# Start-up order of the node pass: table preparation moved into the first block's step, and the second block's load issued after the table loads

A Trainium2 kernel in raw Bass, reviewed for correctness before it was run.

## The reference

~~~python
import numpy as np
import jax
import jax.numpy as jnp
def _softmax(x, axis=-1):
    return jax.nn.softmax(x, axis=axis)
def _gelu(x):
    return jax.nn.gelu(x, approximate=True)
def _silu(x):
    return jax.nn.silu(x)
def _sigmoid(x):
    return jax.nn.sigmoid(x)
def _layernorm(x, axis=-1, eps=1e-05):
    m = jnp.mean(x, axis=axis, keepdims=True)
    v = jnp.var(x, axis=axis, keepdims=True)
    return (x - m) / jnp.sqrt(v + eps)
def _scatter_add(tgt, idx, src, axis=0):
    return tgt.at[idx].add(src)
def _segment_sum(src, seg, n):
    return jax.ops.segment_sum(src, seg, n)
kernel_name = 'mk_gnn_preln_d1_gnn_r64_8986c4'
def setup_inputs(seed: int=0):
    np.random.seed(seed)
    _w = jnp.asarray
    def _rec_inputs():
        import jax
        import jax.numpy as jnp
        _gk = jax.random.key(seed)
        x = -8.776e-05 + 1 * jax.random.normal(jax.random.fold_in(_gk, 1), (50000, 128), jnp.float32)
        src = jax.random.randint(jax.random.fold_in(_gk, 2), (25000,), 0, 50000, jnp.int32)
        dst = jax.random.randint(jax.random.fold_in(_gk, 3), (25000,), 0, 50000, jnp.int32)
        _o = jnp.argsort(dst, stable=True)
        src = src[_o]
        dst = dst[_o]
        edge_type_4 = jax.random.randint(jax.random.fold_in(_gk, 12), (25000,), 0, 4, jnp.int32)
        node_type_3 = jax.random.randint(jax.random.fold_in(_gk, 13), (50000,), 0, 3, jnp.int32)
        return (x, src, dst, edge_type_4, node_type_3)
    x, src, dst, edge_type_4, node_type_3 = _rec_inputs()
    def _L0_gnn_setup():
        import jax, jax.numpy as jnp
        import numpy as np
        import math
        N, E, D, T, R, H = (625, 10000, 128, 3, 4, 8)
        DK = D // H
        def _hgt_forward(node_inp, node_type, edge_index, edge_type, Wk, bk, Wq, bq, Wv, bv, Wa, ba, rel_pri, rel_att, rel_msg, skip, ln_g, ln_b):
            n = node_inp.shape[0]
            out_dim = Wk.shape[2]
            n_heads, d_k = (rel_att.shape[1], rel_att.shape[2])
            sqrt_dk = math.sqrt(d_k)
            rng = jnp.arange(n)
            def type_proj(W, b):
                all_t = jnp.einsum('ni,tio->tno', node_inp, W) + b[:, None, :]
                return all_t[node_type, rng]
            k = type_proj(Wk, bk)
            q = type_proj(Wq, bq)
            v = type_proj(Wv, bv)
            src, dst = (edge_index[0], edge_index[1])
            q_e = q[dst].reshape(-1, n_heads, d_k)
            k_e = k[src].reshape(-1, n_heads, d_k)
            v_e = v[src].reshape(-1, n_heads, d_k)
            k_rot = jnp.zeros_like(k_e)
            msg = jnp.zeros_like(v_e)
            n_rel = rel_att.shape[0]
            for r in range(n_rel):
                m = (edge_type == r)[:, None, None]
                k_rot = k_rot + jnp.where(m, jnp.einsum('ehd,hdf->ehf', k_e, rel_att[r]), 0.0)
                msg = msg + jnp.where(m, jnp.einsum('ehd,hdf->ehf', v_e, rel_msg[r]), 0.0)
            att = (q_e * k_rot).sum(-1) * rel_pri[edge_type] / sqrt_dk
            seg_max = jax.ops.segment_max(att, dst, num_segments=n)
            seg_max = jnp.where(jnp.isfinite(seg_max), seg_max, 0.0)
            ex = jnp.exp(att - seg_max[dst])
            denom = jax.ops.segment_sum(ex, dst, num_segments=n)[dst] + 1e-16
            alpha = ex / denom
            out_e = (msg * alpha[:, :, None]).reshape(-1, out_dim)
            aggr = jax.ops.segment_sum(out_e, dst, num_segments=n)
            h = jax.nn.gelu(aggr, approximate=False)
            trans_all = jnp.einsum('no,top->tnp', h, Wa) + ba[:, None, :]
            trans = trans_all[node_type, rng]
            a = jax.nn.sigmoid(skip)[node_type][:, None]
            res = trans * a + node_inp * (1.0 - a)
            mu = res.mean(-1, keepdims=True)
            var = ((res - mu) ** 2).mean(-1, keepdims=True)
            normed = (res - mu) * jax.lax.rsqrt(var + 1e-05)
            return normed * ln_g[node_type] + ln_b[node_type]
        key = jax.random.key(seed)
        ks = jax.random.split(key, 16)
        glorot = lambda k, shape, fan: jax.random.normal(k, shape, jnp.float32) * math.sqrt(2.0 / fan)
        inp = {'node_inp': jax.random.normal(ks[0], (N, D), jnp.float32), 'node_type': jax.random.randint(ks[1], (N,), 0, T), 'edge_index': jax.random.randint(ks[2], (2, E), 0, N), 'edge_type': jax.random.randint(ks[3], (E,), 0, R), 'Wk': glorot(ks[4], (T, D, D), 2 * D), 'bk': jnp.zeros((T, D), jnp.float32), 'Wq': glorot(ks[5], (T, D, D), 2 * D), 'bq': jnp.zeros((T, D), jnp.float32), 'Wv': glorot(ks[6], (T, D, D), 2 * D), 'bv': jnp.zeros((T, D), jnp.float32), 'Wa': glorot(ks[7], (T, D, D), 2 * D), 'ba': jnp.zeros((T, D), jnp.float32), 'rel_pri': jnp.ones((R, H), jnp.float32), 'rel_att': glorot(ks[8], (R, H, DK, DK), 2 * DK), 'rel_msg': glorot(ks[9], (R, H, DK, DK), 2 * DK), 'skip': jnp.ones((T,), jnp.float32), 'ln_g': jnp.ones((T, D), jnp.float32), 'ln_b': jnp.zeros((T, D), jnp.float32)}
        return inp
    _L0_gnn_all = _L0_gnn_setup()
    _L0_gnn_in = {k: v for k, v in _L0_gnn_all.items() if k in ('Wk', 'bk', 'Wq', 'bq', 'Wv', 'bv', 'Wa', 'ba', 'rel_pri', 'rel_att', 'rel_msg', 'skip', 'ln_g', 'ln_b')}
    del _L0_gnn_all
    return {'x': x, 'src': src, 'dst': dst, 'edge_type_4': edge_type_4, 'node_type_3': node_type_3, 'L0_gnn_Wk': _L0_gnn_in['Wk'], 'L0_gnn_bk': _L0_gnn_in['bk'], 'L0_gnn_Wq': _L0_gnn_in['Wq'], 'L0_gnn_bq': _L0_gnn_in['bq'], 'L0_gnn_Wv': _L0_gnn_in['Wv'], 'L0_gnn_bv': _L0_gnn_in['bv'], 'L0_gnn_Wa': _L0_gnn_in['Wa'], 'L0_gnn_ba': _L0_gnn_in['ba'], 'L0_gnn_rel_pri': _L0_gnn_in['rel_pri'], 'L0_gnn_rel_att': _L0_gnn_in['rel_att'], 'L0_gnn_rel_msg': _L0_gnn_in['rel_msg'], 'L0_gnn_skip': _L0_gnn_in['skip'], 'L0_gnn_ln_g': _L0_gnn_in['ln_g'], 'L0_gnn_ln_b': _L0_gnn_in['ln_b']}
def reference(x, src, dst, edge_type_4, node_type_3, L0_gnn_Wk, L0_gnn_bk, L0_gnn_Wq, L0_gnn_bq, L0_gnn_Wv, L0_gnn_bv, L0_gnn_Wa, L0_gnn_ba, L0_gnn_rel_pri, L0_gnn_rel_att, L0_gnn_rel_msg, L0_gnn_skip, L0_gnn_ln_g, L0_gnn_ln_b):
    import jax
    import jax.numpy as jnp
    def _L0_gnn_ref(node_inp, node_type, edge_index, edge_type, Wk, bk, Wq, bq, Wv, bv, Wa, ba, rel_pri, rel_att, rel_msg, skip, ln_g, ln_b):
        import jax, jax.numpy as jnp
        import numpy as np
        import math
        N, E, D, T, R, H = (625, 10000, 128, 3, 4, 8)
        DK = D // H
        def _hgt_forward(node_inp, node_type, edge_index, edge_type, Wk, bk, Wq, bq, Wv, bv, Wa, ba, rel_pri, rel_att, rel_msg, skip, ln_g, ln_b):
            n = node_inp.shape[0]
            out_dim = Wk.shape[2]
            n_heads, d_k = (rel_att.shape[1], rel_att.shape[2])
            sqrt_dk = math.sqrt(d_k)
            rng = jnp.arange(n)
            def type_proj(W, b):
                all_t = jnp.einsum('ni,tio->tno', node_inp, W) + b[:, None, :]
                return all_t[node_type, rng]
            k = type_proj(Wk, bk)
            q = type_proj(Wq, bq)
            v = type_proj(Wv, bv)
            src, dst = (edge_index[0], edge_index[1])
            q_e = q[dst].reshape(-1, n_heads, d_k)
            k_e = k[src].reshape(-1, n_heads, d_k)
            v_e = v[src].reshape(-1, n_heads, d_k)
            k_rot = jnp.zeros_like(k_e)
            msg = jnp.zeros_like(v_e)
            n_rel = rel_att.shape[0]
            for r in range(n_rel):
                m = (edge_type == r)[:, None, None]
                k_rot = k_rot + jnp.where(m, jnp.einsum('ehd,hdf->ehf', k_e, rel_att[r]), 0.0)
                msg = msg + jnp.where(m, jnp.einsum('ehd,hdf->ehf', v_e, rel_msg[r]), 0.0)
            att = (q_e * k_rot).sum(-1) * rel_pri[edge_type] / sqrt_dk
            seg_max = jax.ops.segment_max(att, dst, num_segments=n)
            seg_max = jnp.where(jnp.isfinite(seg_max), seg_max, 0.0)
            ex = jnp.exp(att - seg_max[dst])
            denom = jax.ops.segment_sum(ex, dst, num_segments=n)[dst] + 1e-16
            alpha = ex / denom
            out_e = (msg * alpha[:, :, None]).reshape(-1, out_dim)
            aggr = jax.ops.segment_sum(out_e, dst, num_segments=n)
            h = jax.nn.gelu(aggr, approximate=False)
            trans_all = jnp.einsum('no,top->tnp', h, Wa) + ba[:, None, :]
            trans = trans_all[node_type, rng]
            a = jax.nn.sigmoid(skip)[node_type][:, None]
            res = trans * a + node_inp * (1.0 - a)
            mu = res.mean(-1, keepdims=True)
            var = ((res - mu) ** 2).mean(-1, keepdims=True)
            normed = (res - mu) * jax.lax.rsqrt(var + 1e-05)
            return normed * ln_g[node_type] + ln_b[node_type]
        return _hgt_forward(node_inp, node_type, edge_index, edge_type, Wk, bk, Wq, bq, Wv, bv, Wa, ba, rel_pri, rel_att, rel_msg, skip, ln_g, ln_b)
    edge_index = jnp.stack([src, dst])
    h = jnp.maximum(_layernorm(x, axis=-1), 0.0)
    x = x + _L0_gnn_ref(h, node_type_3, edge_index, edge_type_4, L0_gnn_Wk, L0_gnn_bk, L0_gnn_Wq, L0_gnn_bq, L0_gnn_Wv, L0_gnn_bv, L0_gnn_Wa, L0_gnn_ba, L0_gnn_rel_pri, L0_gnn_rel_att, L0_gnn_rel_msg, L0_gnn_skip, L0_gnn_ln_g, L0_gnn_ln_b)
    return x
_drawn_inputs = setup_inputs
def setup_inputs(seed=0):
    import zlib
    import numpy as np
    out = dict(_drawn_inputs(seed))
    spreads = {'L0_gnn_bk': (0.0, 0.8),
     'L0_gnn_bq': (0.0, 0.8),
     'L0_gnn_bv': (0.0, 0.1),
     'L0_gnn_ba': (0.0, 0.1),
     'L0_gnn_rel_pri': (1.0, 0.6),
     'L0_gnn_skip': (1.0, 0.2),
     'L0_gnn_ln_g': (1.0, 0.2),
     'L0_gnn_ln_b': (0.0, 0.1)}
    factors = {}
    for name, (base, spread) in spreads.items():
        noise = np.random.default_rng([zlib.crc32(name.encode()), seed]).standard_normal(out[name].shape)
        drawn = base * np.exp(spread * noise) if base else spread * noise
        out[name] = jnp.asarray(drawn.astype(out[name].dtype))
    for name, factor in factors.items():
        out[name] = (out[name] * factor).astype(out[name].dtype)
    return out
~~~

## The kernel before

This version passed the check below.

Parts that the change does not touch are left out, as marked.

~~~python
import math
import concourse.bass as bass
from concourse import mybir
from contextlib import ExitStack
F32 = mybir.dt.float32
BF16 = mybir.dt.bfloat16
I32 = mybir.dt.int32
ALU = mybir.AluOpType
ACT = mybir.ActivationFunctionType
P = 128
G = 4
W = P * G
LN_EPS = 1e-05
DEN_EPS = 1e-16
FAR = 1e30
EXP_LN_SET = 6
SKIP_ROW = 1 << 16
PARTS = 3
class Step:
    def __init__(self, first, ring, trip=0):
        self.first, self.ring, self.trip = first, ring, trip
        self.c = first + ring * trip
        self.slot = first % ring
        self.round = first // ring + trip
    def back(self, k):
        return Step(self.first - k, self.ring, self.trip)
def gnn_layer(nc, x, src, dst, etype, ntype, Wk, bk, Wq, bq, Wv, bv, Wa, ba,
              rel_pri, rel_att, rel_msg, skip, ln_g, ln_b, table, out):
    N, D = x.shape
    E = src.shape[0]
    T = Wk.shape[0]
    R, H, DK, _ = rel_att.shape
    ROW = table.shape[1]
    TAB = PARTS * T
    assert D == P and H * DK == D
    X0 = 8
    XC = slice(X0, X0 + D)
    C_RSTD, C_BIAS, C_RSTD_KEEP, C_BIAS_KEEP = range(X0 + D, X0 + D + 4)
    assert TAB <= 2 * X0 and C_BIAS_KEEP < ROW
    NG = 2 * G
    TURN = NG * TAB
    NW = P * NG
    NB = -(-N // NW)
    NC = -(-E // W)
    NT = NC * G
    E_LAST = E - (NC - 1) * W
    LO = min(NT, P)
    HI = NT - LO
    FULL = E // P
    REST = E - FULL * P
    RING = 4
    ctx = ExitStack()
    with ctx:
        def sb(name, shape, dt=F32):
            return ctx.enter_context(nc.sbuf_tensor(name, shape, dt))
        sems = {}
        def sem(name):
            if name not in sems:
                sems[name] = ctx.enter_context(nc.semaphore(name))
# ... lines 60 to 68 left out
        NTAB = 6
        tab = sb("tab", [TAB, NTAB, D])
        tab16 = sb("tab16", [TAB, NTAB, D], BF16)
        part_mask = sb("part_mask", [TAB, PARTS])
        type_of_row = sb("type_of_row", [TAB, P])
        spread_type = sb("spread_type", [TAB, P], BF16)
        gate_row = sb("gate_row", [TAB, 3])
        gate = sb("gate", [P, 4, T])
        minus_half = sb("minus_half", [P, NG])
# ... lines 78 to 101 left out
        hd_keep = carve(1)
        rows = sb("rows", [P, RING * NG * ROW])
        assert (NB - 1) % RING == 0
        rows16 = rows[:].bitcast(BF16)
        xa = rows[:].rearrange("p (s g d) -> p s g d", s=RING, g=NG)
        xa16 = rows16.rearrange("p (s g d) -> p s g d", s=RING, g=NG)
        xs = rows[:, NG * ROW:(NG + 2 * G) * ROW].rearrange("p (s g d) -> p s g d", s=2, g=G)
        xd = rows[:, (NG + 2 * G) * ROW:].rearrange("p (s g d) -> p s g d", s=RING, g=G)
        xs16 = rows16[:, 2 * NG * ROW:2 * (NG + 2 * G) * ROW].rearrange("p (s g d) -> p s g d", s=2, g=G)
        xd16 = rows16[:, 2 * (NG + 2 * G) * ROW:].rearrange("p (s g d) -> p s g d", s=RING, g=G)
        done_rows = sb("done_rows", [P, 2 * NG * D])
        oa = done_rows[:].rearrange("p (s g d) -> p s g d", s=2, g=NG)
        oe = done_rows[:].rearrange("p (s g d) -> p s g d", s=RING, g=G)
        tab_r1, tab_r2 = (done_rows[0:TAB, k * NTAB * D:(k + 1) * NTAB * D].rearrange("p (n d) -> p n d", n=NTAB)
                          for k in range(2))
        nt_all = sb("nt_all", [P, NB * NG], I32)
# ... lines 118 to 124 left out
        hc = sb("hc", [P, 2, NG, D])
        hot_t = sb("hot_t", [TAB, RING, 2, W], BF16)
        nm = sb("nm", [P, NG, D])
        rows_f = nm[:].rearrange("p g d -> p (g d)")[:, 0:6 * P].rearrange("p (a k e) -> p a k e", a=2, k=3)
        tab_hi, tab_mid = (hc[0:TAB, k].rearrange("p g d -> p (g d)")[:, 0:NTAB * D // 2].bitcast(BF16)
                           .rearrange("p (n d) -> p n d", n=NTAB) for k in range(2))
        tab_lo = nm[0:TAB].rearrange("p g d -> p (g d)")[:, 0:NTAB * D // 2].bitcast(BF16)\
            .rearrange("p (n d) -> p n d", n=NTAB)
        icur = sb("icur", [P, 2, 2, G], I32)
        scur = sb("scur", [P, RING, G], I32)
        hs = sb("hs", [P, G, D])
        hd = sb("hd", [P, G, D])
        tyb_s = sb("tyb_s", [P, W], BF16)
        tyb_d = sb("tyb_d", [P, RING, W], BF16)
        etb = sb("etb", [P, 2, W], I32)
        dstb = sb("dstb", [P, 2, W + 1], I32)
        step = sb("step", [P, W], I32)
        cut = sb("cut", [P, 2, W])
        top = sb("top", [P, W + 1])
        run = sb("run", [P, 2, W])
        yge2 = sb("yge2", [P, 2, W])
        psum = [ctx.enter_context(nc.psum_tensor(f"bank{i}", [P, W], F32)) for i in range(8)]
        RES_BANKS = ((psum[0], psum[1]), (psum[4], psum[5]))
        block = ctx.enter_context(nc.Block())
        def after(eng, name, value):
            if not isinstance(value, int) or value > 0:
                eng.wait_ge(sem(name), value)
        def hold(eng, name):
            eng.sem_inc(sem(name), 1)
        W_LOADS = 16 * (4 + 2 + H)
        HEAD = 2 * RING
        def steps(eng, body, n, depth):
            trips = (n - 2 - HEAD) // RING
            for j in range(HEAD):
                body(Step(j, RING))
            with eng.Fori(0, trips) as i:
                for u in range(RING):
                    body(Step(HEAD + u, RING, i))
            for j in range(HEAD + trips * RING, n + depth):
                body(Step(j, RING))
        def node_steps(eng, body):
            steps(eng, body, NB, 2)
        def edge_steps(eng, body):
            steps(eng, body, NC, 3)
        def live(s, k, n):
            return not isinstance(s.c, int) or 0 <= s.c - k < n
        def flat(t):
            return t.rearrange("p g d -> p (g d)")
        TAB_A, TAB_G, TAB_B, TAB_K, TAB_V, TAB_Q = range(NTAB)
        @block.sync
        def _(sp):
            def load_x(base, s):
                sp.dma_start(xa[:, s.slot, :, XC], x[bass.ds(base, NW), :].rearrange("(p j) d -> p j d", j=NG))\
                    .then_inc(sem(f"x_in{s.slot}"), 16)
            sp.dma_start(nt_all[:, (NB - 1) * NG:], ntype[N - NW:N].rearrange("(p j) -> p j", j=NG))\
                .then_inc(sem("types_in"), 16)
            sp.dma_start(nt_all[:, 0:(NB - 1) * NG].rearrange("p (b j) -> p b j", j=NG),
                         ntype[0:(NB - 1) * NW].rearrange("(b p j) -> p b j", p=P, j=NG)).then_inc(sem("types_in"), 16)
            ahead = 2
            for b in range(ahead):
                load_x(b * NW, Step(b, RING))
            sp.dma_start(gate[:, 0, :], skip.rearrange("(a t) -> a t", a=1).to_broadcast([P, T]))\
                .then_inc(sem("gates_in"), 16)
            for part in range(PARTS):
                sp.dma_start(gate_row[part * T:(part + 1) * T, 0:1], skip.rearrange("(t a) -> t a", a=1))\
                    .then_inc(sem("gates_in"), 16)
            for part in range(PARTS):
                for k, v in enumerate((ba, ln_g, ln_b, bk, bv, bq)):
                    sp.dma_start(tab[part * T:(part + 1) * T, k, :], v).then_inc(sem("tab_in"), 16)
            sp.wait_ge(sem("cleared"), 1)
            for k, (v, shift) in enumerate(((src, 0), (dst, 0), (dst, 1))):
                sp.dma_start(rows_i[0:LO, 0, k, :],
                             v[shift:shift + LO * P].rearrange("(t e) -> t e", e=P)).then_inc(sem("index_in"), 16)
                n = FULL - LO if REST or not shift else FULL - LO - 1
                sp.dma_start(rows_i[0:n, 1, k, :],
                             v[shift + LO * P:shift + (LO + n) * P].rearrange("(t e) -> t e", e=P))\
                    .then_inc(sem("index_in"), 16)
                tail = v[shift + (LO + n) * P:E]
                sp.dma_start(rows_i[n:n + 1, 1, k, 0:tail.shape[0]],
                             tail.rearrange("(t e) -> t e", t=1)).then_inc(sem("index_in"), 16)
            w = sem("weights_in")
            for dst_w, src_w in ((wk, Wk), (wq, Wq), (wv, Wv), (wa, Wa)):
                sp.dma_start(dst_w[:, :, :], src_w.rearrange("t i o -> i t o")).then_inc(w, 16)
            for dst_w, src_w in ((att_c, rel_att), (msg_c, rel_msg)):
                sp.dma_start(dst_w[:, :, :], src_w.rearrange("r h d f -> (h d) r f")).then_inc(w, 16)
            for h in range(H):
                sp.dma_start(pri[h * DK:(h + 1) * DK, :],
                             rel_pri[:, h:h + 1].rearrange("r a -> a r").to_broadcast([DK, R]),
                             allow_slow_non_contiguous=True).then_inc(w, 16)
            def store(name, rows_out, sbuf, base, slot):
                sp.dma_start(rows_out[bass.ds(base, NW), :].rearrange("(p j) d -> p j d", j=NG), sbuf)\
                    .then_inc(sem(f"{name}{slot}"), 16)
            def node_body(s):
                if live(s, 0, NB):
                    after(sp, "n_sc1", s.c + 1)
                    after(sp, "n_type", s.c + 1)
                    last = isinstance(s.c, int) and s.c == NB - 1
                    if last:
                        q = s.back(1)
                        sp.wait_ge(sem(f"t_out{q.slot}"), 16 * (q.round + 1))
                    store("t_out", table, xa[:, s.slot], N - NW if last else s.c * NW, s.slot)
                if live(s, -ahead, NB):
                    f = s.back(-ahead)
                    after(sp, "n_xb", 2 * (f.c - RING + 1))
                    after(sp, f"t_out{f.slot}", 16 * f.round)
                    load_x(min(f.c * NW, N - NW) if isinstance(f.c, int) else f.c * NW, f)
                if isinstance(s.c, int) and s.c == NB:
                    for slot in range(RING):
                        sp.wait_ge(sem(f"t_out{slot}"), 16 * len(range(slot, NB, RING)))
                    sp.sem_inc(sem("table_stored"), 1)
                if live(s, 2, NB):
                    p = s.back(2)
                    after(sp, "n_out", 2 * (p.c + 1))
                    last = isinstance(p.c, int) and p.c == NB - 1
                    if last:
                        q = p.back(1)
                        sp.wait_ge(sem(f"o_out{q.slot % 2}"), 16 * len(range(q.slot % 2, q.c + 1, 2)))
                    store("o_out", out, oa[:, p.slot % 2], N - NW if last else p.c * NW, p.slot % 2)
            node_steps(sp, node_body)
            for slot in range(2):
# ... lines 245 to 264 left out
        def _(pool):
            pool.memset(rows_i[:], -1).then_inc(sem("cleared"), 1)
            pool.memset(xa[:, :, :, 0:X0], 0.0)
            pool.memset(xa[:, :, :, C_BIAS_KEEP + 1:ROW], 0.0)
            pool.memset(minus_half[:], -0.5).then_inc(sem("const"), 1)
            pool.memset(den_eps[:], DEN_EPS).then_inc(sem("const"), 1)
            for t in (ident, ident16):
                pool.memset(t[:], 0.0).then_inc(sem("pool_prep"), 1)
            pool.memset(head_ones[:], 1.0).then_inc(sem("pool_prep"), 1)
            pool.memset(part_mask[:], 1.0).then_inc(sem("pool_prep"), 1)
            pool.wait_ge(sem("pool_prep"), 4)
            for t in (ident, ident16):
                pool.affine_select(out=t[:], in_=t[:], compare_op=ALU.not_equal, fill=1.0, base=0,
                                   pattern=[[-1, P]], channel_multiplier=1).then_inc(sem("const"), 1)
            ho = head_ones[:].rearrange("p (h d) -> p h d", d=DK)
            pool.affine_select(out=ho, in_=ho, compare_op=ALU.is_ge, fill=0.0, base=0,
                               pattern=[[-DK, H], [0, DK]], channel_multiplier=1).then_inc(sem("pool_prep"), 1)
            pool.affine_select(out=part_mask[:], in_=part_mask[:], compare_op=ALU.is_ge, fill=0.0, base=0,
                               pattern=[[-T, PARTS]], channel_multiplier=1).then_inc(sem("pool_prep"), 1)
            pool.wait_ge(sem("pool_prep"), 6)
            pool.affine_select(out=part_mask[:], in_=part_mask[:], compare_op=ALU.is_ge, fill=0.0, base=T - 1,
                               pattern=[[T, PARTS]], channel_multiplier=-1).then_inc(sem("const"), 1)
            pool.affine_select(out=ho, in_=ho, compare_op=ALU.is_ge, fill=0.0, base=DK - 1,
                               pattern=[[DK, H], [0, DK]], channel_multiplier=-1).then_inc(sem("const"), 1)
            pool.iota(type_of_row[:], pattern=[[0, P]], base=0, channel_multiplier=1,
                      allow_small_or_imprecise_dtypes=True).then_inc(sem("const"), 1)
            def linker(name, base):
                k = [0]
                def link(ins):
                    k[0] += 1
                    ins.then_inc(sem(name), 1)
                    after(pool, name, base + k[0])
                    hold(pool, "pool_turns")
                return link
            def norm1(s):
                col = lambda c: xa[:, s.slot, :, c]
                keep = keep_n[:, bass.ds(s.c * NG, NG)]
                link = linker("pool_n1", 4 * s.c)
                link(pool.tensor_scalar(sc1[:, 0], mv1[:, :, 1], LN_EPS, None, ALU.add))
                link(pool.tensor_tensor(col(C_RSTD), sc1[:, 0], minus_half[:], ALU.pow))
                pool.tensor_tensor(col(C_RSTD_KEEP), col(C_RSTD), keep, ALU.mult)
                link(pool.tensor_tensor(sc1[:, 1], mv1[:, :, 0], col(C_RSTD), ALU.mult))
                link(pool.tensor_scalar(col(C_BIAS), sc1[:, 1], -1.0, None, ALU.mult))
                pool.tensor_tensor(col(C_BIAS_KEEP), col(C_BIAS), keep, ALU.mult).then_inc(sem("n_sc1"), 1)
            def norm2(s, n, mv, sc, link, done):
                link(pool.tensor_scalar(sc[:, 0, 0:n], mv[:, 0:n, 1], LN_EPS, None, ALU.add))
                link(pool.tensor_tensor(sc[:, 1, 0:n], sc[:, 0, 0:n], minus_half[:, 0:n], ALU.pow))
                link(pool.tensor_tensor(sc[:, 2, 0:n], mv[:, 0:n, 0], sc[:, 1, 0:n], ALU.mult))
                pool.tensor_scalar(sc[:, 3, 0:n], sc[:, 2, 0:n], -1.0, None, ALU.mult).then_inc(sem(done), 1)
            pool.wait_ge(sem("keep_ready"), 1)
            def node_body(s):
# ... lines 316 to 326 left out
            def gathers(s, k):
                for g in range(G):
                    pool.indirect_dma_start(
                        out=xd[:, s.slot, g, :] if k else xs[:, s.slot % 2, g, :], out_offset=None, in_=table,
                        in_offset=bass.IndirectOffsetOnAxis(ap=icur[:, s.slot % 2, k, g:g + 1], axis=0))\
                        .then_inc(sem(f"g_{'sd'[k]}{s.slot}"), 16)
# ... lines 333 to 344 left out
            pool.wait_ge(sem("n_xb"), 2 * (NB - 1))
            gather_indices(Step(0, RING))
            gathers(Step(0, RING), 0)
            gathers(Step(0, RING), 1)
            def edge_body(s):
                n = s.back(-1)
                if live(s, 2, NC):
                    a = s.back(2)
                    after(pool, "e_top", a.c + 1)
                    hold(pool, "pool_turns")
                    pool.tensor_tensor(from_left, top[:, 0:W], cut[:, a.slot % 2], ALU.add).then_inc(sem("e_left"), 1)
                if live(s, 3, NC):
                    p = s.back(3)
# ... lines 358 to 360 left out
                if live(s, 1, NC):
# ... lines 362 to 365 left out
                    pool.tensor_tensor(step[:], dstb[:, b.slot % 2, 1:W + 1], dstb[:, b.slot % 2, 0:W],
                                       ALU.subtract).then_inc(sem("e_step"), 1)
                if live(s, -1, NC):
                    gather_indices(n)
# ... lines 370 to 372 left out
                if live(s, 3, NC):
# ... lines 374 to 376 left out
                    pool.tensor_tensor(oe[:, p.slot], xd[:, p.slot, :, XC],
                                       yge2[:, p.slot % 2].rearrange("p (g d) -> p g d", g=G), ALU.add)\
                        .then_inc(sem("e_out"), 1)
                    pool.tensor_copy(scur[:, p.slot], index[:, p.c, 2, :] if isinstance(p.c, int) else
# ... lines 381 to 387 left out
                if live(s, 3, NC):
                    if isinstance(p.c, int) and p.c == 0:
                        pool.wait_ge(sem("nodes_stored"), 1)
                    for g in range(G):
                        pool.indirect_dma_start(
                            out=out, out_offset=bass.IndirectOffsetOnAxis(ap=scur[:, p.slot, g:g + 1], axis=0),
                            in_=oe[:, p.slot, g, :], in_offset=None, bounds_check=N - 1, oob_is_err=False)\
                            .then_inc(sem(f"scattered{p.slot}"), 16)
            edge_steps(pool, edge_body)
            for slot in range(RING):
                pool.wait_ge(sem(f"scattered{slot}"), 16 * G * len(range(slot, NC, RING)))
        @block.scalar
        def _(act):
            act.wait_ge(sem("gates_in"), 16 * (1 + PARTS))
            act.activation(gate[:, 1, :], gate[:, 0, :], ACT.Exp, scale=-1.0).then_inc(sem("gate_exp"), 1)
            act.activation(gate_row[:, 1:2], gate_row[:, 0:1], ACT.Exp, scale=-1.0).then_inc(sem("gate_exp"), 1)
            def keep_hot(s):
                after(act, "n_hot_ps", s.c + 1)
# ... lines 406 to 486 left out
        def _(pe):
            pe.wait_ge(sem("const"), 7)
            pe.wait_ge(sem("tables_ready"), 1)
            pe.wait_ge(sem("hot_n_ready"), 1)
            def by_type(ps, hot, tab_row, start, stop):
                for g in range(G):
                    ins = pe.matmul(ps[:, g * P:(g + 1) * P], hot[:, g * P:(g + 1) * P], tab16[:, tab_row, :],
                                    start=start, stop=stop, skip_group_check=True)
                return ins
# ... lines 496 to 503 left out
            def node_body(s):
                if live(s, 1, NB):
# ... lines 506 to 508 left out
                    for h, res in enumerate(RES_BANKS[p.slot % 2]):
                        after(pe, "n_hc", 2 * p.c + h + 1)
                        pe.matmul(res[:], ident[:], flat(hc[:, p.slot % 2, h * G:(h + 1) * G]),
                                  start=True, stop=False, skip_group_check=True)
                        by_type(res, hot_t[:, p.slot, h], TAB_A, False, True).then_inc(sem("n_res"), 1)
                if live(s, 2, NB):
                    p = s.back(2)
# ... lines 516 to 525 left out
                if live(s, -1, NB):
                    if live(s, 2, NB):
                        after(pe, "n_y", 2 * p.c + 2)
                    turn_hot(s.back(-1))
            turn_hot(Step(0, RING))
            pe.wait_ge(sem("rows_ready"), 1)
            for k in range(3):
# ... lines 533 to 539 left out
            def project(ps, weights, tab_row, rows_m, hot, s):
                for t in range(T):
                    pe.matmul(ps[:], weights[:, t], rows_m[:, t], start=(t == 0), stop=False)
                return pe.matmul(ps[:], tab16[:, tab_row, :], hot, start=False, stop=True)
            def edge_body(s):
                c, b, a, z = s, s.back(1), s.back(2), s.back(3)
# ... lines 546 to 575 left out
                if live(s, 0, NC):
                    after(pe, "e_hot", c.c + 1)
                    pe.matmul(psum[2][:], spread_type[:], hot_t[:, c.slot, 0], start=True, stop=True)\
                        .then_inc(sem("e_spread"), 1)
                    after(pe, "e_qs", c.c)
                    pe.matmul(psum[5][:], spread_type[:], hot_t[:, c.slot, 1], start=True, stop=True)\
                        .then_inc(sem("e_spread"), 1)
                if live(s, 1, NC):
# ... lines 584 to 590 left out
                    ins.then_inc(sem("e_msg"), 1)
                    after(pe, "e_prod", b.c + 1)
                    after(pe, "e_tyb", 2 * (min(b.c + 2, NC) if isinstance(b.c, int) else b.c + 2))
                    pe.matmul(psum[5][:], head_ones[:], prod, start=True, stop=True).then_inc(sem("e_att"), 1)
                if live(s, 2, NC):
                    after(pe, "e_y2", a.c)
                    after(pe, "e_gm", a.c + 1)
                    for g in range(G):
                        cols = slice(g * P, (g + 1) * P)
                        for t in range(T):
                            pe.matmul(psum[6][:, cols], gm[:, t, cols], wa[:, t], start=(t == 0), stop=False)
                        ins = pe.matmul(psum[6][:, cols], hot_t[:, a.slot, 1, cols], tab16[:, TAB_A, :],
                                        start=False, stop=True)
                    ins.then_inc(sem("e_res"), 1)
            edge_steps(pe, edge_body)
        @block.vector
        def _(dve):
            chain = [0]
            def link(ins):
                chain[0] += 1
                ins.then_inc(sem("dve_prep"), 1)
                dve.wait_ge(sem("dve_prep"), chain[0])
            dve.memset(top[:, W:W + 1], 0.0)
            dve.memset(run[:, :, W - 1:W], 0.0)
            dve.memset(hot_flat[:, NB * NG * TAB:], 0.0)
            dve.memset(dstb[:, 0, 0:1], -1).then_inc(sem("dve_init"), 1)
            def one_hot(hot, types, n):
                v = hot.rearrange("p n (k t) -> p n k t", k=PARTS)
                for t in range(T):
                    ins = dve.tensor_scalar(v[:, :, :, t], types.unsqueeze(2).to_broadcast([P, n, PARTS]),
                                            float(t), None, ALU.is_equal)
                return ins
            dve.wait_ge(sem("types_in"), 32)
            one_hot(hot_n, nt_all[:], NB * NG).then_inc(sem("hot_n_ready"), 1)
            dve.wait_ge(sem("gate_exp"), 2)
            link(dve.tensor_scalar(gate[:, 1, :], gate[:, 1, :], 1.0, None, ALU.add))
            link(dve.reciprocal(gate[:, 2, :], gate[:, 1, :]))
            link(dve.tensor_scalar(gate[:, 3, :], gate[:, 2, :], -1.0, 1.0, ALU.mult, ALU.add))
            link(dve.tensor_scalar(gate_row[:, 1:2], gate_row[:, 1:2], 1.0, None, ALU.add))
            link(dve.reciprocal(gate_row[:, 2:3], gate_row[:, 1:2]))
            dve.wait_ge(sem("hot_n_ready"), 1)
            link(dve.tensor_scalar(keep_n[:], hot_n[:, :, 0], gate[:, 3, 0:1], None, ALU.mult))
            link(dve.scalar_tensor_tensor(keep_n[:], hot_n[:, :, 1], gate[:, 3, 1:2], keep_n[:], ALU.mult, ALU.add))
            dve.scalar_tensor_tensor(keep_n[:], hot_n[:, :, 2], gate[:, 3, 2:3], keep_n[:], ALU.mult, ALU.add)\
                .then_inc(sem("keep_ready"), 1)
            dve.wait_ge(sem("tab_in"), 16 * PARTS * NTAB)
            link(dve.tensor_scalar(tab[:, TAB_A, :], tab[:, TAB_A, :], gate_row[:, 2:3], None, ALU.mult))
            link(dve.tensor_copy(tab_hi, tab[:]))
            link(dve.tensor_tensor(tab_r1, tab[:], tab_hi, ALU.subtract))
            link(dve.tensor_copy(tab_mid, tab_r1))
            link(dve.tensor_tensor(tab_r2, tab_r1, tab_mid, ALU.subtract))
            link(dve.tensor_copy(tab_lo, tab_r2))
            dve.wait_ge(sem("const"), 7)
            link(dve.tensor_scalar(tab16[:], tab_hi, part_mask[:, 0:1], None, ALU.mult))
            for part, t in ((1, tab_mid), (2, tab_lo)):
                link(dve.scalar_tensor_tensor(tab16[:], t, part_mask[:, part:part + 1], tab16[:],
                                              ALU.mult, ALU.add))
            dve.scalar_tensor_tensor(spread_type[:], type_of_row[:], float(T - 1), type_of_row[:],
                                     ALU.is_le, ALU.mult).then_inc(sem("tables_ready"), 1)
            def prepare_edges():
                dve.wait_ge(sem("index_in"), 16 * 9)
                dve.tensor_copy(rows_f, rows_i[:]).then_inc(sem("rows_ready"), 1)
                dve.wait_ge(sem("cols_ps"), 3)
                for k in range(3):
                    last = dve.tensor_copy(cols_f[:, k, :], psum[k][:, 0:NT])
                link(last)
                for k in range(2):
                    dve.tensor_scalar(index[:, :, k, :], cols_f[:, k, :].rearrange("p (c g) -> p c g", g=G),
                                      0.0, None, ALU.max).then_inc(sem("index_ready"), 1)
                link(dve.tensor_tensor(last_of_run[:], cols_f[:, 1, :], cols_f[:, 2, :], ALU.is_equal))
                dve.scalar_tensor_tensor(index[:, :, 2, :], last_of_run[:].rearrange("p (c g) -> p c g", g=G),
                                         float(SKIP_ROW), cols_f[:, 1, :].rearrange("p (c g) -> p c g", g=G),
                                         ALU.mult, ALU.add).then_inc(sem("index_ready"), 1)
                dve.wait_ge(sem("weights_in"), W_LOADS)
                link(dve.tensor_scalar(pri[:], pri[:], 1.0 / math.sqrt(DK), None, ALU.mult))
                per_head = lambda t: t.rearrange("p (h f) -> p h f", h=H)
                for r in range(R):
                    for to, from_, scale in ((att_w, att_c, pri[:, r:r + 1]), (msg_w, msg_c, 1.0)):
                        dve.scalar_tensor_tensor(per_head(to[:, r]),
                                                 from_[:, r].unsqueeze(1).to_broadcast([P, H, DK]), scale,
                                                 per_head(head_ones[:]), ALU.mult, ALU.mult)
                for t in range(T):
                    ins = dve.tensor_scalar(wa[:, t], wa[:, t], gate[:, 2, t:t + 1], None, ALU.mult)
                ins.then_inc(sem("weights_ready"), 1)
            def stats(rows_of, n, b, mv, name, count, ready=None):
                for g in range(n):
                    if ready:
                        ready(g)
                    ins = dve.bn_stats(b[:, g], rows_of(g))
                ins.then_inc(sem(name + "_parts"), 1)
                after(dve, name + "_parts", count + 1)
                hold(dve, "dve_turns")
                for g in range(n):
                    ins = dve.bn_aggr(mv[:, g], b[:, g])
                ins.then_inc(sem(name), 1)
            def node_body(s):
                if live(s, 0, NB):
                    after(dve, f"x_in{s.slot}", 16 * (s.round + 1))
                    after(dve, "n_sc1", s.c)
                    dve.tensor_copy(xa16[:, s.slot, :, 0:TAB], hot_n[:, bass.ds(s.c * NG, NG), :]).then_inc(sem("n_type"), 1)
                    stats(lambda g: xa[:, s.slot, g, XC], NG, bst, mv1, "n_mv1", s.c)
                    if isinstance(s.c, int) and s.c == 0:
                        prepare_edges()
                if live(s, 1, NB):
                    p = s.back(1)
                    after(dve, "n_sc2", p.c)
                    res = RES_BANKS[p.slot % 2]
                    stats(lambda g: res[g // G][:, g % G * P:(g % G + 1) * P], NG, bst2, mv2, "n_mv2", p.c,
                          lambda g: after(dve, "n_res", 2 * p.c + g // G + 1) if g % G == 0 else None)
                if live(s, 2, NB):
                    p = s.back(2)
                    after(dve, "n_nm", p.c + 1)
                    halves = [flat(nm[:, h * G:(h + 1) * G]) for h in range(2)]
                    for h in range(2):
                        after(dve, "n_g", 2 * p.c + h + 1)
                        dve.tensor_tensor(halves[h], halves[h], psum[2 + h][:], ALU.mult).then_inc(sem("n_y"), 1)
                    after(dve, f"o_out{p.slot % 2}", 16 * (2 * p.round + p.slot // 2))
                    for h, bank in enumerate((6, 7)):
                        after(dve, "n_y", 2 * p.c + h + 1)
                        after(dve, "n_xb", 2 * p.c + h + 1)
                        dve.tensor_tensor(flat(oa[:, p.slot % 2, h * G:(h + 1) * G]), halves[h], psum[bank][:],
                                          ALU.add).then_inc(sem("n_out"), 1)
            node_steps(dve, node_body)
            def mask(out_ap, types, value, rows_in):
                return dve.scalar_tensor_tensor(out_ap, types, float(value), rows_in, ALU.is_equal, ALU.mult)
            def edge_body(s):
                c, b, a, z = s, s.back(1), s.back(2), s.back(3)
                if live(s, 1, NC):
                    after(dve, "e_turned", b.c + 1)
                    after(dve, "e_tyb", 2 * (b.c + 1))
                    after(dve, "e_q", b.c)
                    for t in range(T):
                        ins = mask(hdm[:, t], tyb_d[:, b.slot], t, psum[1][:])
                    ins.then_inc(sem("e_hdm"), 1)
                if live(s, 2, NC):
                    dve.tensor_copy(top[:, 0:1], top[:, W:W + 1])
                    after(dve, "e_cut", a.c + 1)
                    after(dve, "e_att", a.c + 1)
                    at = a.slot % 2
                    dve.tensor_tensor_scan(top[:, 1:W + 1], cut[:, at], psum[5][:], top[:, W:W + 1],
                                           ALU.add, ALU.max).then_inc(sem("e_top"), 1)
                    after(dve, "e_top", a.c + 1)
                    dve.tensor_tensor(te[:, 1], psum[5][:], top[:, 1:W + 1], ALU.subtract).then_inc(sem("e_te1"), 1)
                if live(s, 3, NC):
                    after(dve, "e_res", z.c + 1)
                    after(dve, "e_hc", z.c + 1)
                    dve.tensor_tensor(hd_keep, hd_keep, psum[6][:], ALU.add).then_inc(sem("e_sum"), 1)
                if live(s, 2, NC):
                    after(dve, "e_left", a.c + 1)
                    dve.tensor_tensor(te[:, 0], from_left, top[:, 1:W + 1], ALU.subtract).then_inc(sem("e_te"), 1)
                if live(s, 3, NC):
                    after(dve, "e_sum", z.c + 1)
# ... lines 743 to 749 left out
                if live(s, 2, NC):
                    after(dve, "e_ce", a.c + 1)
                    after(dve, "e_msg", a.c + 1)
                    dve.tensor_tensor(pm, psum[4][:], ce[:, 1], ALU.mult).then_inc(sem("e_pm"), 1)
                    dve.tensor_tensor_scan(run[:, 1], ce[:, 0], ce[:, 1], run[:, 1, W - 1:W],
                                           ALU.mult, ALU.add).then_inc(sem("e_wsum"), 1)
                    after(dve, "e_pm", a.c + 1)
                    dve.tensor_tensor_scan(run[:, 0], ce[:, 0], pm, run[:, 0, W - 1:W],
                                           ALU.mult, ALU.add).then_inc(sem("e_run"), 1)
                if live(s, 3, NC):
                    after(dve, "e_nm", z.c + 1)
                    after(dve, "e_g", z.c + 1)
                    dve.tensor_tensor(yge, nme, psum[7][:], ALU.mult).then_inc(sem("e_y"), 1)
                    after(dve, "e_y", z.c + 1)
                    after(dve, "e_b", z.c + 1)
                    after(dve, "e_out", z.c - 1)
                    dve.tensor_tensor(yge2[:, z.slot % 2], yge, psum[6][:], ALU.add).then_inc(sem("e_y2"), 1)
                if live(s, 2, NC):
                    after(dve, "e_inv0", a.c + 1)
                    after(dve, "e_wsum", a.c + 1)
                    dve.scalar_tensor_tensor(nt1, run[:, 1], DEN_EPS, inv0, ALU.add, ALU.mult)\
                        .then_inc(sem("e_nt"), 1)
                    after(dve, "e_nt", 2 * a.c + 1)
                    dve.scalar_tensor_tensor(nt2, nt1, 2.0, inv0, ALU.subtract, ALU.mult).then_inc(sem("e_nt"), 1)
                    after(dve, "e_nt", 2 * a.c + 2)
                    after(dve, "e_run", a.c + 1)
                    dve.scalar_tensor_tensor(ag, nt2, -1.0, run[:, 0], ALU.mult, ALU.mult)\
                        .then_inc(sem("e_ag"), 1)
                if live(s, 1, NC):
# ... lines 779 to 783 left out
                    after(dve, "e_qs", b.c + 1)
                    dve.tensor_tensor(prod, psum[3][:], qs, ALU.mult).then_inc(sem("e_prod"), 1)
                if live(s, 2, NC):
                    after(dve, "e_ge", a.c + 1)
# ... lines 788 to 798 left out
TABLE_ROW = 144
_INS = ["x", "src", "dst", "edge_type_4", "node_type_3"] + [
    "L0_gnn_" + n for n in ("Wk", "bk", "Wq", "bq", "Wv", "bv", "Wa", "ba", "rel_pri", "rel_att",
                            "rel_msg", "skip", "ln_g", "ln_b")]
def kernel(**inputs):
# ... lines 804 to 808 left out
    for name in _INS:
        a = np.ascontiguousarray(inputs[name])
        arrays["in_" + name] = a
        args.append(nc.dram_tensor("in_" + name, a.shape, mybir.dt.from_np(a.dtype), kind="ExternalInput").ap())
    shape = inputs["x"].shape
    args.append(nc.dram_tensor("out_x", shape, F32, kind="ExternalOutput").ap())
    table = nc.dram_tensor("node_table", (shape[0], TABLE_ROW), F32, kind="Internal").ap()
# ... lines 816 to 819 left out
~~~

## The change

The first block's statistics should start as soon as its rows have landed, instead of waiting behind 18 small table loads and the three-way bf16 split of the tables. VectorE therefore does the type copy and statistics of block 0 first, so that GpSimd can begin its normalisation, and then runs `prepare_tables()` followed by `prepare_edges()`. On the sync queue only block 0 is loaded ahead of the gate and table loads. Block 1 follows them, because it is needed later.

~~~diff
--- before.py
+++ after.py
@@ -180,18 +180,19 @@
                 .then_inc(sem("types_in"), 16)
             sp.dma_start(nt_all[:, 0:(NB - 1) * NG].rearrange("p (b j) -> p b j", j=NG),
                          ntype[0:(NB - 1) * NW].rearrange("(b p j) -> p b j", p=P, j=NG)).then_inc(sem("types_in"), 16)
             ahead = 2
-            for b in range(ahead):
-                load_x(b * NW, Step(b, RING))
+            load_x(0, Step(0, RING))
             sp.dma_start(gate[:, 0, :], skip.rearrange("(a t) -> a t", a=1).to_broadcast([P, T]))\
                 .then_inc(sem("gates_in"), 16)
             for part in range(PARTS):
                 sp.dma_start(gate_row[part * T:(part + 1) * T, 0:1], skip.rearrange("(t a) -> t a", a=1))\
                     .then_inc(sem("gates_in"), 16)
             for part in range(PARTS):
                 for k, v in enumerate((ba, ln_g, ln_b, bk, bv, bq)):
                     sp.dma_start(tab[part * T:(part + 1) * T, k, :], v).then_inc(sem("tab_in"), 16)
+            for b in range(1, ahead):
+                load_x(b * NW, Step(b, RING))
             sp.wait_ge(sem("cleared"), 1)
             for k, (v, shift) in enumerate(((src, 0), (dst, 0), (dst, 1))):
                 sp.dma_start(rows_i[0:LO, 0, k, :],
                              v[shift:shift + LO * P].rearrange("(t e) -> t e", e=P)).then_inc(sem("index_in"), 16)
@@ -632,22 +633,23 @@
             link(dve.tensor_scalar(keep_n[:], hot_n[:, :, 0], gate[:, 3, 0:1], None, ALU.mult))
             link(dve.scalar_tensor_tensor(keep_n[:], hot_n[:, :, 1], gate[:, 3, 1:2], keep_n[:], ALU.mult, ALU.add))
             dve.scalar_tensor_tensor(keep_n[:], hot_n[:, :, 2], gate[:, 3, 2:3], keep_n[:], ALU.mult, ALU.add)\
                 .then_inc(sem("keep_ready"), 1)
-            dve.wait_ge(sem("tab_in"), 16 * PARTS * NTAB)
-            link(dve.tensor_scalar(tab[:, TAB_A, :], tab[:, TAB_A, :], gate_row[:, 2:3], None, ALU.mult))
-            link(dve.tensor_copy(tab_hi, tab[:]))
-            link(dve.tensor_tensor(tab_r1, tab[:], tab_hi, ALU.subtract))
-            link(dve.tensor_copy(tab_mid, tab_r1))
-            link(dve.tensor_tensor(tab_r2, tab_r1, tab_mid, ALU.subtract))
-            link(dve.tensor_copy(tab_lo, tab_r2))
-            dve.wait_ge(sem("const"), 7)
-            link(dve.tensor_scalar(tab16[:], tab_hi, part_mask[:, 0:1], None, ALU.mult))
-            for part, t in ((1, tab_mid), (2, tab_lo)):
-                link(dve.scalar_tensor_tensor(tab16[:], t, part_mask[:, part:part + 1], tab16[:],
-                                              ALU.mult, ALU.add))
-            dve.scalar_tensor_tensor(spread_type[:], type_of_row[:], float(T - 1), type_of_row[:],
-                                     ALU.is_le, ALU.mult).then_inc(sem("tables_ready"), 1)
+            def prepare_tables():
+                dve.wait_ge(sem("tab_in"), 16 * PARTS * NTAB)
+                link(dve.tensor_scalar(tab[:, TAB_A, :], tab[:, TAB_A, :], gate_row[:, 2:3], None, ALU.mult))
+                link(dve.tensor_copy(tab_hi, tab[:]))
+                link(dve.tensor_tensor(tab_r1, tab[:], tab_hi, ALU.subtract))
+                link(dve.tensor_copy(tab_mid, tab_r1))
+                link(dve.tensor_tensor(tab_r2, tab_r1, tab_mid, ALU.subtract))
+                link(dve.tensor_copy(tab_lo, tab_r2))
+                dve.wait_ge(sem("const"), 7)
+                link(dve.tensor_scalar(tab16[:], tab_hi, part_mask[:, 0:1], None, ALU.mult))
+                for part, t in ((1, tab_mid), (2, tab_lo)):
+                    link(dve.scalar_tensor_tensor(tab16[:], t, part_mask[:, part:part + 1], tab16[:],
+                                                  ALU.mult, ALU.add))
+                dve.scalar_tensor_tensor(spread_type[:], type_of_row[:], float(T - 1), type_of_row[:],
+                                         ALU.is_le, ALU.mult).then_inc(sem("tables_ready"), 1)
             def prepare_edges():
                 dve.wait_ge(sem("index_in"), 16 * 9)
                 dve.tensor_copy(rows_f, rows_i[:]).then_inc(sem("rows_ready"), 1)
                 dve.wait_ge(sem("cols_ps"), 3)
@@ -689,8 +691,9 @@
                     after(dve, "n_sc1", s.c)
                     dve.tensor_copy(xa16[:, s.slot, :, 0:TAB], hot_n[:, bass.ds(s.c * NG, NG), :]).then_inc(sem("n_type"), 1)
                     stats(lambda g: xa[:, s.slot, g, XC], NG, bst, mv1, "n_mv1", s.c)
                     if isinstance(s.c, int) and s.c == 0:
+                        prepare_tables()
                         prepare_edges()
                 if live(s, 1, NB):
                     p = s.back(1)
                     after(dve, "n_sc2", p.c)
~~~

## The check

The check is the build for the chip, then a run in the instruction-level simulator with its race detector on. The run must end, and the outputs must be finite and agree with the reference within bounds. The ways it can end:

A. it passes
B. a data race: two accesses to the same memory (SBUF, PSUM or DRAM) that nothing orders, a PSUM bank conflict among them
C. a semaphore race: a wait that different increments can meet, or an increment or clear that is not ordered with a wait and can change what the wait sees
D. deadlock or hang: instructions wait on each other for ever, whether the build finds the cycle, the simulator stops, or the run times out
E. NaN or inf turns up in an output or on the way
F. wrong values: finite, but they differ from the reference by more than the check allows
G. a read of memory that was never written or still holds another tile's data, or an access out of bounds
H. the build refuses the kernel: no space, an operand or instruction that the hardware rules do not allow, or a check of the builder such as low-precision accumulation
I. the chip stops the program with an error

## The review, before the run

**Least trusted: first columns of `xa`, slot 0 (GpSimd against VectorE).** GpSimd's second instruction is `pool.memset(xa[:, :, :, 0:X0], 0.0)`, which carries no increment. It clears the first 8 fp32 words (32 bytes) of every row in all four slots. In step 0 VectorE writes `dve.tensor_copy(xa16[:, s.slot, :, 0:TAB], ...)`. With TAB = 9 that is the first 18 bytes of the same rows, so both engines write the same bytes.

In the old version `dve.wait_ge(sem("const"), 7)` ran before `node_steps`. The `const` increments come later in GpSimd's program than the memset, so that wait ordered the copy after it. The wait has now moved into `prepare_tables()`, which runs after the copy and after `stats`.

The waits VectorE makes before the copy are these:
- `types_in` 32: sync-queue DMAs that wait for nothing.
- `gate_exp` 2: ScalarE after `gates_in`, which are again sync-queue DMAs.
- `hot_n_ready` and `dve_prep`: VectorE's own increments.
- `x_in0` 16: `load_x(0, Step(0, RING))`, issued before `sp.wait_ge(sem("cleared"), 1)`.
- `after(dve, "n_sc1", s.c)`: the value is 0, so `after` emits no wait.

None of these comes from GpSimd. The memset and the copy are an unordered write pair. In time the small memset probably finishes first, so the values may well be right. If it came late it would erase the one-hot types stored in the table. A detector that follows semaphores must report it. Step 1 and later are safe, because VectorE has passed `const` by then.

**`hc` as scratch (`tab_hi`, `tab_mid`).** Block 0's `n_mv1` used to come after the tables; now it comes before. GpSimd can therefore raise `n_sc1` while the split still uses `hc`. The writer of `hc` is not shown. If it is ScalarE and it runs `keep_hot` for step 0 first, it is safe: that waits on `n_hot_ps`, which TensorE produces only after `tables_ready`. If `hc` is written before `keep_hot`, this is a second race of the same kind.

**`nm` as scratch (`tab_lo`, `rows_f`).** Safe. `prepare_edges` overwrites `nm` after the linked read of `tab_lo`. Block 0's normal use of `nm` follows `n_mv2`, which VectorE produces in step 1.

**`done_rows` (`tab_r1`, `tab_r2`).** Safe. VectorE first writes `oa` in step 2, after the linked reads.

**`tab16`, `spread_type`.** TensorE waits `tables_ready` 1 before using either. The `tab16` writes are linked ahead of that increment.

**Counts.** `chain[0]` advances in the order the closures are built, which is still VectorE's program order: 7 links, then 9 in `prepare_tables`, then those of `prepare_edges`. `tab_in` still reaches 16·3·6 = 288. `x_in1` still receives one 16 for block 1. `const` still totals 7: two fills, two identities, `part_mask`, `head_ones` and the iota.

**Deadlock.** VectorE's step 0 before the tables needs only DMAs, ScalarE's exponentials and itself. TensorE waits for `tables_ready`, then `rows_ready`, and VectorE gives both in that order. The `cols_ps` wait follows `rows_ready`, as before. The later load of block 1 waits on nothing new. No cycle appears in the code shown.

**PSUM.** No bank assignment changes. The index transposes in banks 0 to 2 still follow `rows_ready`.

**Numerics, shapes, build.** The arithmetic, operands, dtypes and allocations are unchanged. `bn_stats` reads only `XC`, which `x_in0` covers. No new uninitialised read appears.

Chances: A 7%, B 88%, C 1%, D 1%, E 0.5%, F 1%, G 1%, H 0.3%, I 0.2%.
Forecast: B.

## The result

The version failed with a data race.

~~~text
RaceCondition: Single-core race (core 0)
WRITE(rows) without proper synchronization with prior op WRITE(rows) which is Pool instruction #6, but this WRITE is only synchronized with Pool instructions through #4.
Prior Instruction I-462 :  PL Memset out=[dt.float32@rows_set:[[4608, 128], [144, 32], [1, 8]]] mode=Const constant=0 
Current Instruction I-6121 : DVE TensorCopy wait:S[x_in0]>=16 out=[dt.bfloat16@rows_set:[[9216, 128], [288, 8], [1, 9]]] in=[dt.bfloat16@arena_set:[[35840, 128], [1, 72]]]  update:S[n_type]++1
~~~

## The repair

A later version passed the same check. Against the failing version:

~~~diff
--- before.py
+++ after.py
@@ -628,27 +628,27 @@
             link(dve.reciprocal(gate[:, 2, :], gate[:, 1, :]))
             link(dve.tensor_scalar(gate[:, 3, :], gate[:, 2, :], -1.0, 1.0, ALU.mult, ALU.add))
             link(dve.tensor_scalar(gate_row[:, 1:2], gate_row[:, 1:2], 1.0, None, ALU.add))
             link(dve.reciprocal(gate_row[:, 2:3], gate_row[:, 1:2]))
             dve.wait_ge(sem("hot_n_ready"), 1)
             link(dve.tensor_scalar(keep_n[:], hot_n[:, :, 0], gate[:, 3, 0:1], None, ALU.mult))
             link(dve.scalar_tensor_tensor(keep_n[:], hot_n[:, :, 1], gate[:, 3, 1:2], keep_n[:], ALU.mult, ALU.add))
             dve.scalar_tensor_tensor(keep_n[:], hot_n[:, :, 2], gate[:, 3, 2:3], keep_n[:], ALU.mult, ALU.add)\
                 .then_inc(sem("keep_ready"), 1)
+            dve.wait_ge(sem("const"), 7)
             def prepare_tables():
                 dve.wait_ge(sem("tab_in"), 16 * PARTS * NTAB)
                 link(dve.tensor_scalar(tab[:, TAB_A, :], tab[:, TAB_A, :], gate_row[:, 2:3], None, ALU.mult))
                 link(dve.tensor_copy(tab_hi, tab[:]))
                 link(dve.tensor_tensor(tab_r1, tab[:], tab_hi, ALU.subtract))
                 link(dve.tensor_copy(tab_mid, tab_r1))
                 link(dve.tensor_tensor(tab_r2, tab_r1, tab_mid, ALU.subtract))
                 link(dve.tensor_copy(tab_lo, tab_r2))
-                dve.wait_ge(sem("const"), 7)
                 link(dve.tensor_scalar(tab16[:], tab_hi, part_mask[:, 0:1], None, ALU.mult))
                 for part, t in ((1, tab_mid), (2, tab_lo)):
                     link(dve.scalar_tensor_tensor(tab16[:], t, part_mask[:, part:part + 1], tab16[:],
                                                   ALU.mult, ALU.add))
                 dve.scalar_tensor_tensor(spread_type[:], type_of_row[:], float(T - 1), type_of_row[:],
                                          ALU.is_le, ALU.mult).then_inc(sem("tables_ready"), 1)
             def prepare_edges():
                 dve.wait_ge(sem("index_in"), 16 * 9)
                 dve.tensor_copy(rows_f, rows_i[:]).then_inc(sem("rows_ready"), 1)
~~~

## Which parts matter

Each of these was run through the same check:

- only the part of the repair at lines 637 to 637 (from `def prepare_tables():`) of the failing version: passed the check
- only the part of the repair at lines 645 to 645 (from `dve.wait_ge(sem("const"), 7)`) of the failing version: failed with a data race, as before

## Why

**The pair of writes.** GpSimd's second instruction in its body is `pool.memset(xa[:, :, :, 0:X0], 0.0)`, with no increment attached. The tool prints it as `[[4608, 128], [144, 32], [1, 8]]`. That is 32 rows per partition (4 slots × 8 rows), a pitch of 144 words (4 · 8 · 144 = 4608), and the first 8 words of each row.

VectorE's write is `dve.tensor_copy(xa16[:, s.slot, :, 0:TAB], ...)`, printed as `[[9216, 128], [288, 8], [1, 9]]`. This covers eight bf16 rows at the same pitch, 9 elements each. Its 18 bytes per row lie inside the 32 bytes that the memset clears.

The tool shows `wait:S[x_in0]>=16`. The code waits for `16 * (s.round + 1)` on `x_in{s.slot}`, so slot 0 with 16 means round 0, which is step 0.

**How the order was lost.** In the version before, `dve.wait_ge(sem("const"), 7)` stood in straight-line code ahead of `node_steps(dve, node_body)`. All seven `const` increments are on GpSimd instructions that follow the memset in GpSimd's program: `minus_half`, `den_eps`, two identities, `part_mask`, `head_ones` and the iota. The wait stands ahead of VectorE's first reads of `part_mask` and `type_of_row`. It also ordered the memset before the copy of step 0.

The change wraps that code in `prepare_tables()` and calls it after the copy and `stats` of step 0. What VectorE waits on before the copy is then `types_in`, `gate_exp`, `hot_n_ready`, `dve_prep` and `x_in0`. These are raised by DMAs of the sync queue, by ScalarE or by VectorE itself. `after(dve, "n_sc1", s.c)` has value 0 there and emits nothing. The load behind `x_in0` is issued before `sp.wait_ge(sem("cleared"), 1)`, so it carries no order from GpSimd either.

The tool says VectorE is synchronised with Pool only through #4, while the memset is #6. If the numbers are consecutive, #5 is the `rows_i` memset and #4 lies before the Pool body. What #1 to #4 are is not shown.

**The repair.** It adds `dve.wait_ge(sem("const"), 7)` after `keep_ready` is raised, ahead of `node_steps`, and deletes the same wait inside `prepare_tables`. The added line alone passed the check. The deletion alone failed with a data race as before, as it must, since it leaves VectorE with no `const` wait in the code shown. So the added line is the whole cure, and the deletion only drops a wait that is already met.

It is a real cure: the copy now cannot start until GpSimd instructions later than the memset have completed. The intended reordering survives, since block 0's copy and statistics still precede the tables.

**What else the passing runs show.** The passing versions still raise block 0's `n_mv1` before the tables are split, and they still issue block 1's load late. So neither the use of `hc` as scratch nor the change on the sync queue is a fault under this check.

**Not settled.** Whether the memset ever lands after the copy in time is not shown. A wait for `const` at 1, or an increment on the memset itself with a wait for it, should also order the pair. Both are not run.

## On a chip

The hazard is real on a chip by the code: if the memset landed after the copy, block 0's one-hot type columns would be zero in `xa` and could be stored so in `table`. The Trainium skill's "Trainium Architecture — The Big Picture" says that engines run in parallel and are synchronised only by semaphores, and none orders this pair. Nothing shown measures how often the bad order would occur; the copy waits for DMAs and ScalarE first, so it may be rare.

## The review in hindsight

The review was right in letter and place. The deciding step was to list every wait that VectorE meets before the first copy and ask which engine raises each: "None of these comes from GpSimd." That included seeing that `n_sc1` has value 0 in step 0 and that `x_in0` is issued ahead of `cleared`. The overlap was also worked out in bytes, 18 inside 32, and the tool's two access patterns agree.

The second suspicion, `hc` as scratch against block 0's earlier `n_mv1`, was left conditional because the writer of `hc` stands in lines left out. The passing run with only the added wait closes it as far as this check goes. The remark that the memset "probably finishes first" remains an estimate that no run tests.

## What to carry to other kernels

When a wait moves later, list everything its engine does between the old place and the new one, and check each access against all the producer's earlier instructions, not just the data the wait was written for. A set-up memset without an increment of its own depends for its order on something later in the same engine's program, here the `const` increments on later GpSimd instructions, so moving the wait for that can expose it. Check the first trip separately: waits whose value is 0 there order nothing, and later trips may be safe only through a wait met during the first.
